# A change to a kernel

A Trainium2 kernel in raw Bass. Each change is traced through the code before it is run; then its result is given, and at the end why.

## The inputs

From the reference program:

~~~python
kernel_name = 'mk_seq_preln_d1_jaxref_r8_70b7c2'
~~~

The reference program's inputs, by name, type and shape:

~~~text
L0_attn_x: float32 [2, 1024, 256]
L0_attn_w_in: float32 [1024, 256]
L0_attn_w_out: float32 [256, 512]
L0_attn_conv_w: float32 [512, 1, 4]
L0_attn_conv_b: float32 [512]
L0_attn_D: float32 [512]
L0_ffn_wq: float32 [256, 2048]
L0_ffn_bq: float32 [2048]
L0_ffn_wk: float32 [256, 2048]
L0_ffn_bk: float32 [2048]
L0_ffn_wv: float32 [256, 2048]
L0_ffn_bv: float32 [2048]
L0_ffn_wo: float32 [2048, 256]
L0_ffn_bo: float32 [256]
L0_ffn_ln1_w: float32 [256]
L0_ffn_ln1_b: float32 [256]
L0_ffn_ln2_w: float32 [256]
L0_ffn_ln2_b: float32 [256]
L0_ffn_w_gate: float32 [256, 4]
L0_ffn_we1: float32 [4, 256, 256]
L0_ffn_be1: float32 [4, 256]
L0_ffn_we2: float32 [4, 256, 256]
L0_ffn_be2: float32 [4, 256]
~~~

## The kernel

This version passes the check below. Parts that the changes do not touch are left out, as marked.

~~~python
from contextlib import ExitStack
import concourse.bass as bass
from concourse import mybir
F32 = mybir.dt.float32
F32R = mybir.dt.float32r
BF16 = mybir.dt.bfloat16
ALU = mybir.AluOpType
ACT = mybir.ActivationFunctionType
AX = mybir.AxisListType
P = 128
BATCH, SEQ, D = 2, 1024, 256
TOK = BATCH * SEQ
DC = D // P
DI = 512
IB = DI // P
TAPS = 4
HEADS, HD = 16, 128
EXPERTS, EI = 4, 256
IC = EI // P
HALF = SEQ // 2
TG = HALF // P
GROUPS = TOK // HALF
QB = SEQ // P
SCALE = float(HD) ** -0.5
EPS = 1e-5
BIG = -1e30
WQK = 4 * P + 2
WOV = D + 1
def scores_width(i):
    return max(256, (i + 1) * P)
def score_banks(i):
    return 1 if scores_width(i) <= 512 else 2
def spread(buf, i):
    nb = score_banks(i)
    return buf[:, 0:nb, 0:scores_width(i) // nb]
def packed(buf, i):
    return buf[:, 0:scores_width(i)].rearrange("p (a n) -> p a n", a=score_banks(i))
CHUNKS = [(i, j, min(4, i + 1 - j)) for i in range(QB) for j in range(0, i + 1, 4)]
NCH = len(CHUNKS)
FIRST_CHUNK = [min(c for c in range(NCH) if CHUNKS[c][0] == i) for i in range(QB)]
LAST_CHUNK = [max(c for c in range(NCH) if CHUNKS[c][0] == i) for i in range(QB)]
CHUNKS_TO_HALF = [LAST_CHUNK[3] + 1, NCH]
PE_STEPS = [
    [("S", 0), ("V", 0)],
    [("S", 1), ("V", 1)],
    [("S", 2)],
    [("S", 3), ("Q", 0)],
    [("T", 0), ("S", 4), ("Q", 1)],
    [("T", 1)],
    [("T", 2), ("S", 5)],
    [("T", 3), ("Q", 2)],
    [("T", 4), ("S", 6)],
    [("O", 0), ("T", 5)],
    [("S", 7), ("W", 0), ("W", 1)],
    [("T", 6)],
    [("Q", 3)],
    [("T", 7)],
    [("O", 1)],
    [("W", 2), ("W", 3)],
]
FOLLOW = {
    "S": [("max", 0), ("exp", 0), ("recip", 1), ("norm", 1)],
    "V": [("v_hi", 0), ("v_lo", 0)],
    "Q": [("q_cos", 0), ("q_swap", 0), ("q_sin", 0), ("q_rope", 1), ("q_hi", 2), ("q_lo", 2)],
# ... lines 65 to 68 left out
MISC = [(op, k) for step in PE_STEPS for op, k in step if op in "VQOW"]
def unit_order():
    order, later = [], [[] for _ in range(len(PE_STEPS) + 4)]
    for n, step in enumerate(PE_STEPS):
        for op, k in step:
            parts = [("C", c) for c in range(FIRST_CHUNK[k], LAST_CHUNK[k] + 1)] if op == "T" else [(op, k)]
            for part, a in parts:
                order.append((part, a))
                for what, lag in FOLLOW[part]:
                    if lag:
                        later[n + lag].append((what, a))
                    else:
                        order.append((what, a))
        order += later[n]
    return order + [x for rest in later[len(PE_STEPS):] for x in rest]
UNIT = unit_order()
def wait(eng, sem, value):
    if not isinstance(value, int) or value > 0:
        eng.wait_ge(sem, value)
def conv_layer(nc, x, w_in_t, w_out_t, conv_par, ln1, ident_d, x2_d, h0_d, h1h, h1l, h1f):
    with ExitStack() as ctx:
        def sb(name, shape, dt=F32):
            return ctx.enter_context(nc.sbuf_tensor(name, shape, dt))
        def pb(name, shape, dt=F32):
            return ctx.enter_context(nc.psum_tensor(name, shape, dt))
        def sem(name):
            return ctx.enter_context(nc.semaphore("a_" + name))
        ident = sb("a_ident", [P, P])
# ... lines 97 to 102 left out
        woh = sb("woh", [P, IB, D], F32R)
        wol = sb("wol", [P, IB, D], F32R)
# ... lines 105 to 122 left out
        ps_t = pb("a_ps_t", [P, DC, HALF])
# ... lines 124 to 136 left out
        norm_done = sem("norm_done")
# ... lines 138 to 307 left out
def attention(nc, w_qk, w_v, w_ov, rope, ident_d, identb_d, mask_d, h1h, h1l, h1f, acc):
    with ExitStack() as ctx:
        def sb(name, shape, dt=F32):
            return ctx.enter_context(nc.sbuf_tensor(name, shape, dt))
        def pb(name, shape, dt=F32):
            return ctx.enter_context(nc.psum_tensor(name, shape, dt))
        def sem(name):
            return ctx.enter_context(nc.semaphore("b_" + name))
        ident = sb("b_ident", [P, P])
        identb = sb("b_identb", [P, P], BF16)
        mask = sb("b_mask", [P, 2 * P], BF16)
# ... lines 319 to 323 left out
        wv = sb("b_wv", [P, DC, P])
        wov = sb("b_wov", [P, WOV])
        woh = sb("b_woh", [P, D], F32R)
        wol = sb("b_wol", [P, D], F32R)
        bv = sb("b_bv", [P, 1])
        qkh = [sb(f"b_qkh{b}", [P, 2, SEQ], F32R) for b in range(BATCH)]
        qkl = [sb(f"b_qkl{b}", [P, 2, SEQ], F32R) for b in range(BATCH)]
        rot = sb("b_rot", [P, 2, HALF])
        swp = sb("b_swp", [P, 2, HALF])
        vh = sb("b_vh", [P, QB, HD], F32R)
        vl = sb("b_vl", [P, QB, HD], F32R)
        prob = [sb(f"b_prob{i}", [P, SEQ]) for i in range(4)]
        pth = [sb(f"b_pth{f}", [P, 4 * f + 4, HALF], F32R) for f in range(2)]
        ptl = [sb(f"b_ptl{f}", [P, 4 * f + 4, HALF], F32R) for f in range(2)]
        oh = [sb(f"b_oh{f}", [P, HALF], F32R) for f in range(2)]
        ol = [sb(f"b_ol{f}", [P, HALF], F32R) for f in range(2)]
        nmax = sb("b_nmax", [P, BATCH, QB])
        rsum = sb("b_rsum", [P, BATCH, QB])
        rinv = sb("b_rinv", [P, BATCH, QB])
        ps_s = [pb(f"b_ps_s{i}", [P, 2, HALF]) for i in range(2)]
        ps_t = pb("b_ps_t", [P, 2, HALF])
        ps_m = pb("b_ps_m", [P, 2, HALF])
        const_loaded = sem("const_loaded")
        qk_loaded = sem("qk_loaded")
        v_loaded = sem("v_loaded")
        ov_loaded = sem("ov_loaded")
        zeroed = sem("zeroed")
        wqk_hi, wqk_lo = sem("wqk_hi"), sem("wqk_lo")
        wo_hi, wo_lo = sem("wo_hi"), sem("wo_lo")
        s_done, max_done, exp_done = sem("s_done"), sem("max_done"), sem("exp_done")
        recip_done, norm_done = sem("recip_done"), sem("norm_done")
        t_done, p_hi, p_lo = sem("t_done"), sem("p_hi"), sem("p_lo")
        q_done, q_cos, q_swap, q_sin = sem("q_done"), sem("q_cos"), sem("q_swap"), sem("q_sin")
        q_rope, q_hi, q_lo = sem("q_rope"), sem("q_hi"), sem("q_lo")
        v_done, v_hi, v_lo = sem("v_done"), sem("v_hi"), sem("v_lo")
        o_done, o_hi, o_lo = sem("o_done"), sem("o_hi"), sem("o_lo")
        w_done, acc_done = sem("w_done"), sem("acc_done")
        EXP0, T0, P0, O0, W0, ACC0 = 2, NCH, 2, 2, 4, 4
        block = ctx.enter_context(nc.Block())
        @block.sync
        def _(sp):
            sp.sem_inc(exp_done, EXP0)
            sp.sem_inc(t_done, T0)
            sp.sem_inc(p_lo, P0)
            sp.sem_inc(o_done, O0)
            sp.sem_inc(w_done, W0)
            sp.sem_inc(acc_done, ACC0)
# ... lines 371 to 377 left out
            with sp.Fori(0, HEADS) as h:
# ... lines 379 to 384 left out
            sp.wait_ge(qk_loaded, 16 * (HEADS + 1))
            sp.wait_ge(ov_loaded, 16 * (HEADS + 1))
            sp.wait_ge(v_loaded, 16 * (HEADS + 1))
        def piece(k):
            return k % 2, k // 2
        @block.gpsimd
        def _(pool):
# ... lines 392 to 407 left out
            with pool.Fori(0, HEADS) as h:
                for b in range(BATCH):
                    for op, k in UNIT:
                        if op == "norm":
                            pool.wait_ge(recip_done, h * 16 + 8 * b + k + 1)
                            row = prob[k % 4][:, 0:(k + 1) * P]
                            nc.gpsimd.tensor_tensor(row, row, rinv[:, b, k:k + 1].to_broadcast([P, (k + 1) * P]),
                                                    ALU.mult).then_inc(norm_done, 1)
                        elif op == "q_sin":
                            sin(k, h * 8 + 4 * b + k + 5)
                        elif op == "q_rope":
                            rotate(k, h * 8 + 4 * b + k + 5)
        @block.scalar
        def _(act):
            def split_qk(n):
                act.wait_ge(qk_loaded, 16 * n)
# ... lines 424 to 427 left out
            def swap(k, n, free):
                which = piece(k)[0]
                act.wait_ge(q_cos, n)
                wait(act, q_rope, free)
                lo, hi = slice(0, HD // 2), slice(HD // 2, HD)
                for to, of in ((lo, hi), (hi, lo)):
                    ins = nc.scalar.activation(swp[to, k % 2, :], ps_m[of, q_bank(k), :], ACT.Identity,
# ... lines 435 to 441 left out
            q_bank = lambda k: k % 2
            split_qk(1)
            for k in range(4):
                swap(k, k + 1, k - 1)
                high(k, k + 1, qkh[0])
            q_bank = lambda k: MISC.index(("Q", k)) % 2
            with act.Fori(0, HEADS) as h:
                for b in range(BATCH):
                    if b == 0:
                        act.wait_ge(ov_loaded, h * 16 + 16)
                        act.wait_ge(w_done, h * 8 + 4)
                        nc.scalar.activation(woh[:], wov[:, 0:D], ACT.Copy).then_inc(wo_hi, 1)
                    else:
                        act.wait_ge(q_done, h * 8 + 8)
                        split_qk(h + 2)
                    for op, k in UNIT:
                        if op == "exp":
                            act.wait_ge(max_done, h * 16 + 8 * b + k + 1)
                            n = LAST_CHUNK[k - 4] + 1 + T0 if k >= 4 else LAST_CHUNK[k + 4] + 1
                            act.wait_ge(t_done, h * (2 * NCH) + NCH * b + n)
                            nc.scalar.activation(packed(prob[k % 4], k), spread(ps_s[k % 2], k), ACT.Exp,
                                                 bias=nmax[:, b, k:k + 1], accum_out=rsum[:, b, k:k + 1]).then_inc(exp_done, 1)
                        elif op == "p_hi":
                            i, j, n = CHUNKS[k]
                            f = i // 4
                            act.wait_ge(t_done, h * (2 * NCH) + NCH * b + k + 1 + T0)
                            act.wait_ge(o_done, h * 4 + 2 * b + f + 1)
                            nc.scalar.activation(pth[f][:, j:j + n, (i % 4) * P:(i % 4 + 1) * P],
                                                 ps_t[:, k % 2, 0:n * P].rearrange("p (n q) -> p n q", n=n),
                                                 ACT.Copy).then_inc(p_hi, 1)
                        elif op == "q_swap":
                            at = h * 8 + 4 * b + k + 5
                            swap(k, at, at - 2)
                        elif op == "q_hi":
                            high(k, h * 8 + 4 * b + k + 5, qkh[1 - b])
                        elif op == "v_hi":
                            act.wait_ge(v_done, h * 4 + 2 * b + k + 1)
                            act.wait_ge(o_done, h * 4 + 2 * b + 2)
                            nc.scalar.activation(vh[:, 4 * k:4 * k + 4, :],
                                                 ps_m[:, MISC.index(("V", k)) % 2, :].rearrange("p (n d) -> p n d", n=4),
                                                 ACT.Copy).then_inc(v_hi, 1)
                        elif op == "o_hi":
                            act.wait_ge(o_done, h * 4 + 2 * b + k + 1 + O0)
                            act.wait_ge(w_done, h * 8 + 4 * b + 2 * k + 2)
                            act.wait_ge(wo_lo, h + 1)
                            nc.scalar.activation(oh[k][:], ps_m[:, MISC.index(("O", k)) % 2, :], ACT.Identity,
                                                 bias=bv[:, 0:1]).then_inc(o_hi, 1)
        @block.vector
        def _(dve):
# ... lines 491 to 517 left out
            with dve.Fori(0, HEADS) as h:
                for b in range(BATCH):
                    if b == 0:
                        dve.wait_ge(wo_hi, h + 1)
                        nc.vector.tensor_tensor(wol[:], wov[:, 0:D], woh[:], ALU.subtract)
                        nc.vector.tensor_copy(bv[:], wov[:, D:D + 1]).then_inc(wo_lo, 1)
                    else:
                        dve.wait_ge(q_swap, h * 8 + 8)
                        split_qk(h + 2)
                        dve.wait_ge(wqk_lo, h + 2)
                    for op, k in UNIT:
                        if op == "max":
                            dve.wait_ge(s_done, h * 16 + 8 * b + k + 1)
                            nc.vector.tensor_reduce(nmax[:, b, k:k + 1], spread(ps_s[k % 2], k), AX.XY, ALU.max,
                                                    negate=True).then_inc(max_done, 1)
                        elif op == "recip":
                            dve.wait_ge(exp_done, h * 16 + 8 * b + k + 1 + EXP0)
                            nc.vector.reciprocal(rinv[:, b, k:k + 1], rsum[:, b, k:k + 1]).then_inc(recip_done, 1)
                        elif op == "p_lo":
                            i, j, n = CHUNKS[k]
                            f, q = i // 4, slice((i % 4) * P, (i % 4 + 1) * P)
                            dve.wait_ge(p_hi, h * (2 * NCH) + NCH * b + k + 1)
                            nc.vector.tensor_tensor(ptl[f][:, j:j + n, q],
                                                    ps_t[:, k % 2, 0:n * P].rearrange("p (n q) -> p n q", n=n),
                                                    pth[f][:, j:j + n, q], ALU.subtract).then_inc(p_lo, 1)
                        elif op == "q_cos":
                            times_cos(k, h * 8 + 4 * b + k + 5, MISC.index(("Q", k)) % 2)
                        elif op == "q_lo":
                            low(k, h * 8 + 4 * b + k + 5, qkh[1 - b], qkl[1 - b])
                        elif op == "v_lo":
                            dve.wait_ge(v_hi, h * 4 + 2 * b + k + 1)
                            nc.vector.tensor_tensor(vl[:, 4 * k:4 * k + 4, :],
                                                    ps_m[:, MISC.index(("V", k)) % 2, :].rearrange("p (n d) -> p n d", n=4),
                                                    vh[:, 4 * k:4 * k + 4, :], ALU.subtract).then_inc(v_lo, 1)
                        elif op == "o_lo":
                            dve.wait_ge(o_hi, h * 4 + 2 * b + k + 1)
                            nc.vector.scalar_tensor_tensor(out=ol[k][:], in0=ps_m[:, MISC.index(("O", k)) % 2, :],
                                                           scalar=bv[:, 0:1], in1=oh[k][:], op0=ALU.add,
                                                           op1=ALU.subtract).then_inc(o_lo, 1)
                        elif op == "acc":
                            dve.wait_ge(w_done, h * 8 + 4 * b + k + 1 + W0)
                            t = b * SEQ + (k // 2) * HALF
                            to = acc[:, k % 2, t:t + HALF]
                            nc.vector.tensor_tensor(to, ps_m[:, MISC.index(("W", k)) % 2, :], to, ALU.add).then_inc(acc_done, 1)
        @block.tensor
        def _(pe):
# ... lines 564 to 571 left out
            def bank_free(m, h, b):
                op, k = MISC[m - 2]
                if m < 2:
                    pe.wait_ge(acc_done, h * 8 + 4 * b + k + 1)
                    pe.wait_ge(q_swap, h * 8 + 4 * b + m + 3)
                elif op == "V":
                    pe.wait_ge(v_lo, h * 4 + 2 * b + k + 1)
                elif op == "Q":
                    pe.wait_ge(q_swap, h * 8 + 4 * b + k + 5)
                elif op == "O":
                    pe.wait_ge(o_lo, h * 4 + 2 * b + k + 1)
                else:
                    pe.wait_ge(acc_done, h * 8 + 4 * b + k + 1 + ACC0)
# ... lines 585 to 591 left out
            with pe.Fori(0, HEADS) as h:
                for b in range(BATCH):
                    for op, k in UNIT:
                        if (op, k) in MISC:
                            m = MISC.index((op, k))
                            bank = m % 2
                        if op == "S":
                            pe.wait_ge(q_lo, h * 8 + 4 * b + (2 if k < 4 else 4))
                            pe.wait_ge(exp_done, h * 16 + 8 * b + k + 1)
                            nb = score_banks(k)
                            w = scores_width(k) // nb
                            q = slice(k * P, (k + 1) * P)
                            for n, (l, r) in enumerate(((qkh, qkh), (qkh, qkl), (qkl, qkh))):
                                for g in range(nb):
                                    nc.tensor.matmul(ps_s[k % 2][:, g, 0:w], l[b][:, 0, q], r[b][:, 1, g * w:(g + 1) * w],
                                                     start=(n == 0), stop=(n == 2 and g < nb - 1))
                            mw = 2 * P if k == 0 else P
                            nc.tensor.matmul(ps_s[k % 2][:, nb - 1, w - mw:w], identb[:], mask[:, 0:mw],
                                             start=False, stop=True).then_inc(s_done, 1)
                        elif op == "C":
                            i, j, n = CHUNKS[k]
                            pe.wait_ge(norm_done, h * 16 + 8 * b + i + 1)
                            pe.wait_ge(p_lo, h * (2 * NCH) + NCH * b + k + 1)
                            for a in range(n):
                                ins = nc.tensor.transpose(ps_t[:, k % 2, a * P:(a + 1) * P],
                                                          prob[i % 4][:, (j + a) * P:(j + a + 1) * P], ident[:])
                            ins.then_inc(t_done, 1)
                        elif op == "V":
                            pe.wait_ge(v_loaded, h * 16 + 16)
                            bank_free(m, h, b)
                            for a in range(4):
                                t = b * SEQ + (4 * k + a) * P
                                for c in range(DC):
                                    ins = nc.tensor.matmul(ps_m[:, bank, a * HD:(a + 1) * HD], h1f[:, c, t:t + P], wv[:, c, :],
                                                           start=(c == 0), stop=(c == DC - 1))
                            ins.then_inc(v_done, 1)
                        elif op == "Q":
                            bank_free(m, h, b)
                            pe.wait_ge(wqk_lo, h + 1 + b)
                            project(k, 1 - b, bank)
                        elif op == "O":
                            bank_free(m, h, b)
                            pe.wait_ge(p_lo, h * (2 * NCH) + NCH * b + CHUNKS_TO_HALF[k] + P0)
                            pe.wait_ge(v_lo, h * 4 + 2 * b + k + 1)
                            last = 4 * k + 3
                            for j in range(last + 1):
                                q0 = min(max(0, j - 4 * k) * P, HALF - 2 * P)
                                for n, (l, r) in enumerate(((vh, pth), (vh, ptl), (vl, pth))):
                                    ins = nc.tensor.matmul(ps_m[:, bank, q0:HALF], l[:, j, :], r[k][:, j, q0:HALF],
                                                           start=(j == 0 and n == 0), stop=(j == last and n == 2))
                            ins.then_inc(o_done, 1)
                        elif op == "W":
                            bank_free(m, h, b)
                            f, d = k // 2, slice((k % 2) * P, (k % 2 + 1) * P)
                            pe.wait_ge(o_lo, h * 4 + 2 * b + f + 1)
                            pe.wait_ge(wo_lo, h + 1)
                            for n, (l, r) in enumerate(((woh, oh), (woh, ol), (wol, oh))):
                                ins = nc.tensor.matmul(ps_m[:, bank, :], l[:, d], r[f][:], start=(n == 0), stop=(n == 2))
                            ins.then_inc(w_done, 1)
def experts(nc, ln2, w_gate, w1, b1, w2, b2, bo, ident_d, x2_d, h0_d, acc, out):
    with ExitStack() as ctx:
        def sb(name, shape, dt=F32):
            return ctx.enter_context(nc.sbuf_tensor(name, shape, dt))
        def pb(name, shape, dt=F32):
            return ctx.enter_context(nc.psum_tensor(name, shape, dt))
        def sem(name):
            return ctx.enter_context(nc.semaphore("c_" + name))
        E = EXPERTS
        TILES = TOK // P
        ident = sb("c_ident", [P, P])
# ... lines 662 to 689 left out
        rest = sb("c_rest", [P, TILES, E])
# ... lines 691 to 722 left out
        HM = E * IC
        OUTS = 1 + E
# ... lines 725 to 952 left out
_CONSTS = ("ident", "identb", "mask", "rope")
def layer(nc, t, x2_d, h0_d, out):
    with ExitStack() as ctx:
        acc = ctx.enter_context(nc.sbuf_tensor("acc", [P, DC, TOK], F32))
        with ExitStack() as held:
            h1f = held.enter_context(nc.sbuf_tensor("h1f", [P, DC, TOK], F32))
            h1h = held.enter_context(nc.sbuf_tensor("h1h", [P, DC, TOK], F32R))
            h1l = held.enter_context(nc.sbuf_tensor("h1l", [P, DC, TOK], F32R))
# ... lines 961 to 963 left out
def kernel(**inputs):
# ... lines 965 to 971 left out
    def head_cols(w, h):
        return w[:, h * HD:(h + 1) * HD].reshape(DC, P, HD).transpose(1, 0, 2).reshape(P, DC * HD)
    heads = [min(h, HEADS - 1) for h in range(HEADS + 1)]
# ... lines 975 to 982 left out
    cos, sin = np.cos(angle), np.sin(angle)
    rope = np.stack([np.concatenate([cos, cos]), np.concatenate([-sin, sin])], 1).astype(np.float32)
    mask = np.where(np.arange(2 * P)[None] <= np.arange(P)[:, None], 0.0, BIG)
# ... lines 986 to 1005 left out
    for name, v in t.items():
        v = np.ascontiguousarray(v)
        arrays[name + "_dram"] = v
        aps[name] = nc.dram_tensor(name + "_dram", v.shape, mybir.dt.from_np(v.dtype), kind="ExternalInput").ap()
    x2_d = nc.dram_tensor("x2_scratch", (TOK, D), F32, kind="Internal").ap()
    h0_d = nc.dram_tensor("h0_scratch", (TOK, D), F32, kind="Internal").ap()
    out = nc.dram_tensor("out_dram", (TOK, D), F32, kind="ExternalOutput").ap()
# ... lines 1013 to 1016 left out
~~~

## The check

Each version is built for the chip and then run in the instruction-level simulator with its race detector on. The run must end, and the outputs must be finite and agree with the reference within bounds. A version can fail by a data race, a semaphore race, a deadlock, NaN or inf, wrong values, a read of memory that it has not written, or a refusal by the build. The simulator fills memory that was never written with NaN and refuses most reads of bytes that still belong to an earlier tile. The race detector takes semaphore waits and drains, with what follows from them, as order. Queue order serves between TensorE's matmuls and transposes, except in the row-tile case below; on another engine it does not order a compute instruction's write after an earlier compute instruction's read, whatever the distance. It also counts as data races, when nothing orders them, two engines on one PSUM bank and 32-partition quadrant, reads included; two matmuls from different row tiles of one tiling mode into one bank and quadrant; and two Pool instructions in which different Q7 cores both read or both write the same 16 partitions, the cores being counted from each operand's start partition. A wait on an engine's compute instruction covers its earlier compute instructions. Most reads of SBUF or PSUM bytes last written under another tensor's name are refused, padding included.

## Change 1, to the kernel above

~~~diff
--- before.py
+++ after.py
@@ -40,48 +40,74 @@
 FIRST_CHUNK = [min(c for c in range(NCH) if CHUNKS[c][0] == i) for i in range(QB)]
 LAST_CHUNK = [max(c for c in range(NCH) if CHUNKS[c][0] == i) for i in range(QB)]
 CHUNKS_TO_HALF = [LAST_CHUNK[3] + 1, NCH]
-PE_STEPS = [
-    [("S", 0), ("V", 0)],
-    [("S", 1), ("V", 1)],
-    [("S", 2)],
-    [("S", 3), ("Q", 0)],
-    [("T", 0), ("S", 4), ("Q", 1)],
-    [("T", 1)],
-    [("T", 2), ("S", 5)],
-    [("T", 3), ("Q", 2)],
-    [("T", 4), ("S", 6)],
-    [("O", 0), ("T", 5)],
-    [("S", 7), ("W", 0), ("W", 1)],
-    [("T", 6)],
-    [("Q", 3)],
-    [("T", 7)],
-    [("O", 1)],
-    [("W", 2), ("W", 3)],
+SLOT_WORK = [
+    [("S", 0, 0), ("T", 6, 1)],
+    [("Q", 0, 0)],
+    [("S", 1, 0), ("T", 7, 1)],
+    [("Q", 1, 0)],
+    [("T", 0, 0), ("S", 2, 0), ("O", 1, 1)],
+    [],
+    [("T", 1, 0), ("S", 3, 0), ("O", 2, 1)],
+    [("V", 0, 0)],
+    [("T", 2, 0), ("S", 4, 0), ("W", 2, 1), ("W", 3, 1)],
+    [("V", 1, 0), ("split_o", 0, 0)],
+    [("T", 3, 0), ("S", 5, 0), ("Q", 2, 0)],
+    [],
+    [("T", 4, 0), ("S", 6, 0), ("O", 0, 0)],
+    [("Q", 3, 0)],
+    [("T", 5, 0), ("S", 7, 0), ("W", 0, 0), ("split_qk", 0, 0)],
+    [("W", 1, 0)],
 ]
+SLOTS = len(SLOT_WORK)
 FOLLOW = {
     "S": [("max", 0), ("exp", 0), ("recip", 1), ("norm", 1)],
     "V": [("v_hi", 0), ("v_lo", 0)],
-    "Q": [("q_cos", 0), ("q_swap", 0), ("q_sin", 0), ("q_rope", 1), ("q_hi", 2), ("q_lo", 2)],
+    "Q": [("q_cos", 0), ("q_swap", 0), ("q_sin", 1), ("q_rope", 1), ("q_hi", 3), ("q_lo", 3)],
     "O": [("o_hi", 0), ("o_lo", 0)],
     "W": [("acc", 0)],
     "C": [("p_hi", 0), ("p_lo", 0)],
 }
-MISC = [(op, k) for step in PE_STEPS for op, k in step if op in "VQOW"]
+MISC = [(op, k) for slot in SLOT_WORK for op, k, _ in slot if op in "VQOW" and (op, k) != ("O", 2)]
+MISC_AGE = {(op, k): age for slot in SLOT_WORK for op, k, age in slot}
+def bank_of(op, k):
+    return MISC.index((op, k)) % 2
 def unit_order():
-    order, later = [], [[] for _ in range(len(PE_STEPS) + 4)]
-    for n, step in enumerate(PE_STEPS):
-        for op, k in step:
+    rows = [[] for _ in range(2 * SLOTS)]
+    for n, slot in enumerate(SLOT_WORK):
+        for op, k, age in slot:
             parts = [("C", c) for c in range(FIRST_CHUNK[k], LAST_CHUNK[k] + 1)] if op == "T" else [(op, k)]
             for part, a in parts:
-                order.append((part, a))
-                for what, lag in FOLLOW[part]:
-                    if lag:
-                        later[n + lag].append((what, a))
-                    else:
-                        order.append((what, a))
-        order += later[n]
-    return order + [x for rest in later[len(PE_STEPS):] for x in rest]
+                rows[n].append((part, a, age))
+                if (part, a) == ("O", 1):
+                    continue
+                for what, lag in FOLLOW.get(part, []):
+                    rows[n + lag].append((what, min(a, 1) if part == "O" else a, age))
+    late = [[(op, k, age + 1) for op, k, age in rows[SLOTS + n]] for n in range(SLOTS)]
+    return [x for n in range(SLOTS) for x in late[n] + rows[n]]
 UNIT = unit_order()
+UNITS = HEADS * BATCH
+class Unit:
+    def __init__(self, n, off):
+        self.n, self.off, self.b = n, off, off % BATCH
+    def count(self, each, k):
+        return self.n * (2 * each) + (self.off * each + k)
+    def head(self, more=0):
+        return self.n + (self.off + more) // BATCH
+def over_units(eng, work):
+    def slots(n, off):
+        for op, k, age in UNIT:
+            last = off - age == UNITS - 1 and isinstance(n, int)
+            if off < age and isinstance(n, int) or off == UNITS and not age:
+                continue
+            if last and op[0] in "Qq" or op == "split_o" and (off - age) % 2 or op == "split_qk" and (off - age) % 2:
+                continue
+            work(op, k, Unit(n, off - age))
+    slots(0, 0)
+    with eng.Fori(0, (UNITS - 2) // 2) as n:
+        slots(n, 1)
+        slots(n, 2)
+    slots(0, UNITS - 1)
+    slots(0, UNITS)
 def wait(eng, sem, value):
     if not isinstance(value, int) or value > 0:
         eng.wait_ge(sem, value)
@@ -358,16 +384,11 @@
         v_done, v_hi, v_lo = sem("v_done"), sem("v_hi"), sem("v_lo")
         o_done, o_hi, o_lo = sem("o_done"), sem("o_hi"), sem("o_lo")
         w_done, acc_done = sem("w_done"), sem("acc_done")
-        EXP0, T0, P0, O0, W0, ACC0 = 2, NCH, 2, 2, 4, 4
         block = ctx.enter_context(nc.Block())
+        def piece(k):
+            return k % 2, k // 2
         @block.sync
         def _(sp):
-            sp.sem_inc(exp_done, EXP0)
-            sp.sem_inc(t_done, T0)
-            sp.sem_inc(p_lo, P0)
-            sp.sem_inc(o_done, O0)
-            sp.sem_inc(w_done, W0)
-            sp.sem_inc(acc_done, ACC0)
             sp.dma_start(wqk[:], w_qk[0]).then_inc(qk_loaded, 16)
             sp.dma_start(cos_sin[:], rope).then_inc(const_loaded, 16)
             sp.dma_start(wv[:], w_v[0].rearrange("p (c n) -> p c n", c=DC)).then_inc(v_loaded, 16)
@@ -375,18 +396,13 @@
             sp.dma_start(ident[:], ident_d).then_inc(const_loaded, 16)
             sp.dma_start(identb[:], identb_d).then_inc(const_loaded, 16)
             sp.dma_start(mask[:], mask_d).then_inc(const_loaded, 16)
-            with sp.Fori(0, HEADS) as h:
+            with sp.Fori(0, HEADS - 1) as h:
                 sp.wait_ge(wqk_lo, h + 1)
                 sp.dma_start(wqk[:], w_qk[h + 1]).then_inc(qk_loaded, 16)
                 sp.wait_ge(wo_lo, h + 1)
                 sp.dma_start(wov[:], w_ov[h + 1]).then_inc(ov_loaded, 16)
                 sp.wait_ge(v_done, h * 4 + 4)
                 sp.dma_start(wv[:], w_v[h + 1].rearrange("p (c n) -> p c n", c=DC)).then_inc(v_loaded, 16)
-            sp.wait_ge(qk_loaded, 16 * (HEADS + 1))
-            sp.wait_ge(ov_loaded, 16 * (HEADS + 1))
-            sp.wait_ge(v_loaded, 16 * (HEADS + 1))
-        def piece(k):
-            return k % 2, k // 2
         @block.gpsimd
         def _(pool):
             nc.gpsimd.memset(acc[:], 0.0).then_inc(zeroed, 1)
@@ -405,33 +421,32 @@
             for k in range(4):
                 sin(k, k + 1)
                 rotate(k, k + 1)
-            with pool.Fori(0, HEADS) as h:
-                for b in range(BATCH):
-                    for op, k in UNIT:
-                        if op == "norm":
-                            pool.wait_ge(recip_done, h * 16 + 8 * b + k + 1)
-                            row = prob[k % 4][:, 0:(k + 1) * P]
-                            nc.gpsimd.tensor_tensor(row, row, rinv[:, b, k:k + 1].to_broadcast([P, (k + 1) * P]),
-                                                    ALU.mult).then_inc(norm_done, 1)
-                        elif op == "q_sin":
-                            sin(k, h * 8 + 4 * b + k + 5)
-                        elif op == "q_rope":
-                            rotate(k, h * 8 + 4 * b + k + 5)
+            def work(op, k, u):
+                if op == "norm":
+                    pool.wait_ge(recip_done, u.count(8, k + 1))
+                    row = prob[k % 4][:, 0:(k + 1) * P]
+                    nc.gpsimd.tensor_tensor(row, row, rinv[:, u.b, k:k + 1].to_broadcast([P, (k + 1) * P]),
+                                            ALU.mult).then_inc(norm_done, 1)
+                elif op == "q_sin":
+                    sin(k, u.count(4, k + 5))
+                elif op == "q_rope":
+                    rotate(k, u.count(4, k + 5))
+            over_units(pool, work)
         @block.scalar
         def _(act):
-            def split_qk(n):
-                act.wait_ge(qk_loaded, 16 * n)
+            def split_qk(loaded):
+                act.wait_ge(qk_loaded, loaded)
                 nc.scalar.activation(wqkh[:, 0:2, :], wqk[:, 0:2 * P].rearrange("p (c n) -> p c n", c=2), ACT.Copy,
                                      scale=SCALE)
                 nc.scalar.activation(wqkh[:, 2:4, :], wqk[:, 2 * P:4 * P].rearrange("p (c n) -> p c n", c=2),
                                      ACT.Copy).then_inc(wqk_hi, 1)
-            def swap(k, n, free):
+            def swap(k, n, bank):
                 which = piece(k)[0]
                 act.wait_ge(q_cos, n)
-                wait(act, q_rope, free)
+                wait(act, q_rope, n - 2)
                 lo, hi = slice(0, HD // 2), slice(HD // 2, HD)
                 for to, of in ((lo, hi), (hi, lo)):
-                    ins = nc.scalar.activation(swp[to, k % 2, :], ps_m[of, q_bank(k), :], ACT.Identity,
+                    ins = nc.scalar.activation(swp[to, k % 2, :], ps_m[of, bank, :], ACT.Identity,
                                                bias=bqk[of, which:which + 1])
                 ins.then_inc(q_swap, 1)
             def high(k, n, dst):
@@ -439,53 +454,45 @@
                 act.wait_ge(q_rope, n)
                 nc.scalar.activation(dst[:, which, half * HALF:(half + 1) * HALF], rot[:, k % 2, :],
                                      ACT.Copy).then_inc(q_hi, 1)
-            q_bank = lambda k: k % 2
-            split_qk(1)
+            split_qk(16)
             for k in range(4):
-                swap(k, k + 1, k - 1)
+                swap(k, k + 1, k % 2)
                 high(k, k + 1, qkh[0])
-            q_bank = lambda k: MISC.index(("Q", k)) % 2
-            with act.Fori(0, HEADS) as h:
-                for b in range(BATCH):
-                    if b == 0:
-                        act.wait_ge(ov_loaded, h * 16 + 16)
-                        act.wait_ge(w_done, h * 8 + 4)
-                        nc.scalar.activation(woh[:], wov[:, 0:D], ACT.Copy).then_inc(wo_hi, 1)
-                    else:
-                        act.wait_ge(q_done, h * 8 + 8)
-                        split_qk(h + 2)
-                    for op, k in UNIT:
-                        if op == "exp":
-                            act.wait_ge(max_done, h * 16 + 8 * b + k + 1)
-                            n = LAST_CHUNK[k - 4] + 1 + T0 if k >= 4 else LAST_CHUNK[k + 4] + 1
-                            act.wait_ge(t_done, h * (2 * NCH) + NCH * b + n)
-                            nc.scalar.activation(packed(prob[k % 4], k), spread(ps_s[k % 2], k), ACT.Exp,
-                                                 bias=nmax[:, b, k:k + 1], accum_out=rsum[:, b, k:k + 1]).then_inc(exp_done, 1)
-                        elif op == "p_hi":
-                            i, j, n = CHUNKS[k]
-                            f = i // 4
-                            act.wait_ge(t_done, h * (2 * NCH) + NCH * b + k + 1 + T0)
-                            act.wait_ge(o_done, h * 4 + 2 * b + f + 1)
-                            nc.scalar.activation(pth[f][:, j:j + n, (i % 4) * P:(i % 4 + 1) * P],
-                                                 ps_t[:, k % 2, 0:n * P].rearrange("p (n q) -> p n q", n=n),
-                                                 ACT.Copy).then_inc(p_hi, 1)
-                        elif op == "q_swap":
-                            at = h * 8 + 4 * b + k + 5
-                            swap(k, at, at - 2)
-                        elif op == "q_hi":
-                            high(k, h * 8 + 4 * b + k + 5, qkh[1 - b])
-                        elif op == "v_hi":
-                            act.wait_ge(v_done, h * 4 + 2 * b + k + 1)
-                            act.wait_ge(o_done, h * 4 + 2 * b + 2)
-                            nc.scalar.activation(vh[:, 4 * k:4 * k + 4, :],
-                                                 ps_m[:, MISC.index(("V", k)) % 2, :].rearrange("p (n d) -> p n d", n=4),
-                                                 ACT.Copy).then_inc(v_hi, 1)
-                        elif op == "o_hi":
-                            act.wait_ge(o_done, h * 4 + 2 * b + k + 1 + O0)
-                            act.wait_ge(w_done, h * 8 + 4 * b + 2 * k + 2)
-                            act.wait_ge(wo_lo, h + 1)
-                            nc.scalar.activation(oh[k][:], ps_m[:, MISC.index(("O", k)) % 2, :], ACT.Identity,
-                                                 bias=bv[:, 0:1]).then_inc(o_hi, 1)
+            def work(op, k, u):
+                if op == "split_o":
+                    act.wait_ge(ov_loaded, u.head() * 16 + 16)
+                    wait(act, w_done, u.count(4, 0))
+                    nc.scalar.activation(woh[:], wov[:, 0:D], ACT.Copy).then_inc(wo_hi, 1)
+                elif op == "split_qk":
+                    act.wait_ge(q_done, u.count(4, 8))
+                    split_qk(u.head(2) * 16 + 16)
+                elif op == "exp":
+                    act.wait_ge(max_done, u.count(8, k + 1))
+                    n = LAST_CHUNK[k - 4] + 1 if k >= 4 else LAST_CHUNK[k + 4] + 1 - NCH
+                    wait(act, t_done, u.count(NCH, n))
+                    nc.scalar.activation(packed(prob[k % 4], k), spread(ps_s[k % 2], k), ACT.Exp,
+                                         bias=nmax[:, u.b, k:k + 1], accum_out=rsum[:, u.b, k:k + 1]).then_inc(exp_done, 1)
+                elif op == "p_hi":
+                    i, j, n = CHUNKS[k]
+                    act.wait_ge(t_done, u.count(NCH, k + 1))
+                    nc.scalar.activation(pth[i // 4][:, j:j + n, (i % 4) * P:(i % 4 + 1) * P],
+                                         ps_t[:, k % 2, 0:n * P].rearrange("p (n q) -> p n q", n=n),
+                                         ACT.Copy).then_inc(p_hi, 1)
+                elif op == "q_swap":
+                    swap(k, u.count(4, k + 5), bank_of("Q", k))
+                elif op == "q_hi":
+                    high(k, u.count(4, k + 5), qkh[1 - u.b])
+                elif op == "v_hi":
+                    act.wait_ge(v_done, u.count(2, k + 1))
+                    nc.scalar.activation(vh[:, 4 * k:4 * k + 4, :],
+                                         ps_m[:, bank_of("V", k), :].rearrange("p (n d) -> p n d", n=4),
+                                         ACT.Copy).then_inc(v_hi, 1)
+                elif op == "o_hi":
+                    act.wait_ge(o_done, u.count(2, k + 1))
+                    act.wait_ge(wo_lo, u.head() + 1)
+                    nc.scalar.activation(oh[k][:], ps_m[:, bank_of("O", k), :], ACT.Identity,
+                                         bias=bv[:, 0:1]).then_inc(o_hi, 1)
+            over_units(act, work)
         @block.vector
         def _(dve):
             def split_qk(n):
@@ -515,50 +522,48 @@
             for k in range(4):
                 times_cos(k, k + 1, k % 2)
                 low(k, k + 1, qkh[0], qkl[0])
-            with dve.Fori(0, HEADS) as h:
-                for b in range(BATCH):
-                    if b == 0:
-                        dve.wait_ge(wo_hi, h + 1)
-                        nc.vector.tensor_tensor(wol[:], wov[:, 0:D], woh[:], ALU.subtract)
-                        nc.vector.tensor_copy(bv[:], wov[:, D:D + 1]).then_inc(wo_lo, 1)
-                    else:
-                        dve.wait_ge(q_swap, h * 8 + 8)
-                        split_qk(h + 2)
-                        dve.wait_ge(wqk_lo, h + 2)
-                    for op, k in UNIT:
-                        if op == "max":
-                            dve.wait_ge(s_done, h * 16 + 8 * b + k + 1)
-                            nc.vector.tensor_reduce(nmax[:, b, k:k + 1], spread(ps_s[k % 2], k), AX.XY, ALU.max,
-                                                    negate=True).then_inc(max_done, 1)
-                        elif op == "recip":
-                            dve.wait_ge(exp_done, h * 16 + 8 * b + k + 1 + EXP0)
-                            nc.vector.reciprocal(rinv[:, b, k:k + 1], rsum[:, b, k:k + 1]).then_inc(recip_done, 1)
-                        elif op == "p_lo":
-                            i, j, n = CHUNKS[k]
-                            f, q = i // 4, slice((i % 4) * P, (i % 4 + 1) * P)
-                            dve.wait_ge(p_hi, h * (2 * NCH) + NCH * b + k + 1)
-                            nc.vector.tensor_tensor(ptl[f][:, j:j + n, q],
-                                                    ps_t[:, k % 2, 0:n * P].rearrange("p (n q) -> p n q", n=n),
-                                                    pth[f][:, j:j + n, q], ALU.subtract).then_inc(p_lo, 1)
-                        elif op == "q_cos":
-                            times_cos(k, h * 8 + 4 * b + k + 5, MISC.index(("Q", k)) % 2)
-                        elif op == "q_lo":
-                            low(k, h * 8 + 4 * b + k + 5, qkh[1 - b], qkl[1 - b])
-                        elif op == "v_lo":
-                            dve.wait_ge(v_hi, h * 4 + 2 * b + k + 1)
-                            nc.vector.tensor_tensor(vl[:, 4 * k:4 * k + 4, :],
-                                                    ps_m[:, MISC.index(("V", k)) % 2, :].rearrange("p (n d) -> p n d", n=4),
-                                                    vh[:, 4 * k:4 * k + 4, :], ALU.subtract).then_inc(v_lo, 1)
-                        elif op == "o_lo":
-                            dve.wait_ge(o_hi, h * 4 + 2 * b + k + 1)
-                            nc.vector.scalar_tensor_tensor(out=ol[k][:], in0=ps_m[:, MISC.index(("O", k)) % 2, :],
-                                                           scalar=bv[:, 0:1], in1=oh[k][:], op0=ALU.add,
-                                                           op1=ALU.subtract).then_inc(o_lo, 1)
-                        elif op == "acc":
-                            dve.wait_ge(w_done, h * 8 + 4 * b + k + 1 + W0)
-                            t = b * SEQ + (k // 2) * HALF
-                            to = acc[:, k % 2, t:t + HALF]
-                            nc.vector.tensor_tensor(to, ps_m[:, MISC.index(("W", k)) % 2, :], to, ALU.add).then_inc(acc_done, 1)
+            def work(op, k, u):
+                if op == "split_o":
+                    dve.wait_ge(wo_hi, u.head() + 1)
+                    nc.vector.tensor_tensor(wol[:], wov[:, 0:D], woh[:], ALU.subtract)
+                    nc.vector.tensor_copy(bv[:], wov[:, D:D + 1]).then_inc(wo_lo, 1)
+                elif op == "split_qk":
+                    dve.wait_ge(q_swap, u.count(4, 8))
+                    split_qk(u.head(2) + 1)
+                    dve.wait_ge(wqk_lo, u.head(2) + 1)
+                elif op == "max":
+                    dve.wait_ge(s_done, u.count(8, k + 1))
+                    nc.vector.tensor_reduce(nmax[:, u.b, k:k + 1], spread(ps_s[k % 2], k), AX.XY, ALU.max,
+                                            negate=True).then_inc(max_done, 1)
+                elif op == "recip":
+                    dve.wait_ge(exp_done, u.count(8, k + 1))
+                    nc.vector.reciprocal(rinv[:, u.b, k:k + 1], rsum[:, u.b, k:k + 1]).then_inc(recip_done, 1)
+                elif op == "p_lo":
+                    i, j, n = CHUNKS[k]
+                    f, q = i // 4, slice((i % 4) * P, (i % 4 + 1) * P)
+                    dve.wait_ge(p_hi, u.count(NCH, k + 1))
+                    nc.vector.tensor_tensor(ptl[f][:, j:j + n, q],
+                                            ps_t[:, k % 2, 0:n * P].rearrange("p (n q) -> p n q", n=n),
+                                            pth[f][:, j:j + n, q], ALU.subtract).then_inc(p_lo, 1)
+                elif op == "q_cos":
+                    times_cos(k, u.count(4, k + 5), bank_of("Q", k))
+                elif op == "q_lo":
+                    low(k, u.count(4, k + 5), qkh[1 - u.b], qkl[1 - u.b])
+                elif op == "v_lo":
+                    dve.wait_ge(v_hi, u.count(2, k + 1))
+                    nc.vector.tensor_tensor(vl[:, 4 * k:4 * k + 4, :],
+                                            ps_m[:, bank_of("V", k), :].rearrange("p (n d) -> p n d", n=4),
+                                            vh[:, 4 * k:4 * k + 4, :], ALU.subtract).then_inc(v_lo, 1)
+                elif op == "o_lo":
+                    dve.wait_ge(o_hi, u.count(2, k + 1))
+                    nc.vector.scalar_tensor_tensor(out=ol[k][:], in0=ps_m[:, bank_of("O", k), :], scalar=bv[:, 0:1],
+                                                   in1=oh[k][:], op0=ALU.add, op1=ALU.subtract).then_inc(o_lo, 1)
+                elif op == "acc":
+                    dve.wait_ge(w_done, u.count(4, k + 1))
+                    t = u.b * SEQ + (k // 2) * HALF
+                    to = acc[:, k % 2, t:t + HALF]
+                    nc.vector.tensor_tensor(to, ps_m[:, bank_of("W", k), :], to, ALU.add).then_inc(acc_done, 1)
+            over_units(dve, work)
         @block.tensor
         def _(pe):
             def project(k, batch, bank):
@@ -569,19 +574,20 @@
                         ins = nc.tensor.matmul(ps_m[:, bank, :], w[:, 2 * which + c, :], r[:, c, t:t + HALF],
                                                start=(q + c == 0), stop=(q == 2 and c == DC - 1))
                 ins.then_inc(q_done, 1)
-            def bank_free(m, h, b):
-                op, k = MISC[m - 2]
-                if m < 2:
-                    pe.wait_ge(acc_done, h * 8 + 4 * b + k + 1)
-                    pe.wait_ge(q_swap, h * 8 + 4 * b + m + 3)
-                elif op == "V":
-                    pe.wait_ge(v_lo, h * 4 + 2 * b + k + 1)
-                elif op == "Q":
-                    pe.wait_ge(q_swap, h * 8 + 4 * b + k + 5)
-                elif op == "O":
-                    pe.wait_ge(o_lo, h * 4 + 2 * b + k + 1)
-                else:
-                    pe.wait_ge(acc_done, h * 8 + 4 * b + k + 1 + ACC0)
+            def bank_free(op, k, u):
+                m, off = MISC.index((op, k)), u.off + MISC_AGE[op, k]
+                while True:
+                    m, off = (m - 2) % len(MISC), off - (m < 2)
+                    before, i = MISC[m]
+                    v = Unit(u.n, off - MISC_AGE[before, i])
+                    if not isinstance(u.n, int):
+                        break
+                    if off < 0:
+                        return
+                    if 0 <= v.off < UNITS - (before == "Q"):
+                        break
+                sem, each, more = {"V": (v_lo, 2, 1), "Q": (q_swap, 4, 5), "O": (o_lo, 2, 1), "W": (acc_done, 4, 1)}[before]
+                pe.wait_ge(sem, v.count(each, i + more))
             pe.wait_ge(wqk_lo, 1)
             for k in range(4):
                 if k >= 2:
@@ -589,65 +595,62 @@
                 project(k, 0, k % 2)
             pe.wait_ge(const_loaded, 16 * 4)
             pe.wait_ge(zeroed, 5)
-            with pe.Fori(0, HEADS) as h:
-                for b in range(BATCH):
-                    for op, k in UNIT:
-                        if (op, k) in MISC:
-                            m = MISC.index((op, k))
-                            bank = m % 2
-                        if op == "S":
-                            pe.wait_ge(q_lo, h * 8 + 4 * b + (2 if k < 4 else 4))
-                            pe.wait_ge(exp_done, h * 16 + 8 * b + k + 1)
-                            nb = score_banks(k)
-                            w = scores_width(k) // nb
-                            q = slice(k * P, (k + 1) * P)
-                            for n, (l, r) in enumerate(((qkh, qkh), (qkh, qkl), (qkl, qkh))):
-                                for g in range(nb):
-                                    nc.tensor.matmul(ps_s[k % 2][:, g, 0:w], l[b][:, 0, q], r[b][:, 1, g * w:(g + 1) * w],
-                                                     start=(n == 0), stop=(n == 2 and g < nb - 1))
-                            mw = 2 * P if k == 0 else P
-                            nc.tensor.matmul(ps_s[k % 2][:, nb - 1, w - mw:w], identb[:], mask[:, 0:mw],
-                                             start=False, stop=True).then_inc(s_done, 1)
-                        elif op == "C":
-                            i, j, n = CHUNKS[k]
-                            pe.wait_ge(norm_done, h * 16 + 8 * b + i + 1)
-                            pe.wait_ge(p_lo, h * (2 * NCH) + NCH * b + k + 1)
-                            for a in range(n):
-                                ins = nc.tensor.transpose(ps_t[:, k % 2, a * P:(a + 1) * P],
-                                                          prob[i % 4][:, (j + a) * P:(j + a + 1) * P], ident[:])
-                            ins.then_inc(t_done, 1)
-                        elif op == "V":
-                            pe.wait_ge(v_loaded, h * 16 + 16)
-                            bank_free(m, h, b)
-                            for a in range(4):
-                                t = b * SEQ + (4 * k + a) * P
-                                for c in range(DC):
-                                    ins = nc.tensor.matmul(ps_m[:, bank, a * HD:(a + 1) * HD], h1f[:, c, t:t + P], wv[:, c, :],
-                                                           start=(c == 0), stop=(c == DC - 1))
-                            ins.then_inc(v_done, 1)
-                        elif op == "Q":
-                            bank_free(m, h, b)
-                            pe.wait_ge(wqk_lo, h + 1 + b)
-                            project(k, 1 - b, bank)
-                        elif op == "O":
-                            bank_free(m, h, b)
-                            pe.wait_ge(p_lo, h * (2 * NCH) + NCH * b + CHUNKS_TO_HALF[k] + P0)
-                            pe.wait_ge(v_lo, h * 4 + 2 * b + k + 1)
-                            last = 4 * k + 3
-                            for j in range(last + 1):
-                                q0 = min(max(0, j - 4 * k) * P, HALF - 2 * P)
-                                for n, (l, r) in enumerate(((vh, pth), (vh, ptl), (vl, pth))):
-                                    ins = nc.tensor.matmul(ps_m[:, bank, q0:HALF], l[:, j, :], r[k][:, j, q0:HALF],
-                                                           start=(j == 0 and n == 0), stop=(j == last and n == 2))
-                            ins.then_inc(o_done, 1)
-                        elif op == "W":
-                            bank_free(m, h, b)
-                            f, d = k // 2, slice((k % 2) * P, (k % 2 + 1) * P)
-                            pe.wait_ge(o_lo, h * 4 + 2 * b + f + 1)
-                            pe.wait_ge(wo_lo, h + 1)
-                            for n, (l, r) in enumerate(((woh, oh), (woh, ol), (wol, oh))):
-                                ins = nc.tensor.matmul(ps_m[:, bank, :], l[:, d], r[f][:], start=(n == 0), stop=(n == 2))
-                            ins.then_inc(w_done, 1)
+            pe.wait_ge(q_swap, 4)
+            def work(op, k, u):
+                if op in ("V", "Q", "O", "W") and (op, k) != ("O", 2):
+                    bank_free(op, k, u)
+                if op == "S":
+                    pe.wait_ge(q_lo, u.count(4, 2 if k < 4 else 4))
+                    wait(pe, exp_done, u.count(8, k - 1))
+                    nb = score_banks(k)
+                    w = scores_width(k) // nb
+                    q = slice(k * P, (k + 1) * P)
+                    for n, (l, r) in enumerate(((qkh, qkh), (qkh, qkl), (qkl, qkh))):
+                        for g in range(nb):
+                            nc.tensor.matmul(ps_s[k % 2][:, g, 0:w], l[u.b][:, 0, q], r[u.b][:, 1, g * w:(g + 1) * w],
+                                             start=(n == 0), stop=(n == 2 and g < nb - 1))
+                    mw = 2 * P if k == 0 else P
+                    nc.tensor.matmul(ps_s[k % 2][:, nb - 1, w - mw:w], identb[:], mask[:, 0:mw],
+                                     start=False, stop=True).then_inc(s_done, 1)
+                elif op == "C":
+                    i, j, n = CHUNKS[k]
+                    pe.wait_ge(norm_done, u.count(8, i + 1))
+                    wait(pe, p_lo, u.count(NCH, k - 1))
+                    for a in range(n):
+                        ins = nc.tensor.transpose(ps_t[:, k % 2, a * P:(a + 1) * P],
+                                                  prob[i % 4][:, (j + a) * P:(j + a + 1) * P], ident[:])
+                    ins.then_inc(t_done, 1)
+                elif op == "V":
+                    pe.wait_ge(v_loaded, u.head() * 16 + 16)
+                    for a in range(4):
+                        t = u.b * SEQ + (4 * k + a) * P
+                        for c in range(DC):
+                            ins = nc.tensor.matmul(ps_m[:, bank_of(op, k), a * HD:(a + 1) * HD], h1f[:, c, t:t + P],
+                                                   wv[:, c, :], start=(c == 0), stop=(c == DC - 1))
+                    ins.then_inc(v_done, 1)
+                elif op == "Q":
+                    pe.wait_ge(wqk_lo, u.head(1) + 1)
+                    project(k, 1 - u.b, bank_of(op, k))
+                elif op == "O":
+                    f = min(k, 1)
+                    pe.wait_ge(p_lo, u.count(NCH, CHUNKS_TO_HALF[f]))
+                    pe.wait_ge(v_lo, u.count(2, f + 1))
+                    last = 4 * f + 3
+                    for j in range(4 if k == 2 else 0, 8 if k == 2 else 4):
+                        q0 = min(max(0, j - 4 * f) * P, HALF - 2 * P)
+                        for n, (l, r) in enumerate(((vh, pth), (vh, ptl), (vl, pth))):
+                            ins = nc.tensor.matmul(ps_m[:, bank_of(op, f), q0:HALF], l[:, j, :], r[f][:, j, q0:HALF],
+                                                   start=(j == 0 and n == 0), stop=(j == last and n == 2))
+                    if k != 1:
+                        ins.then_inc(o_done, 1)
+                elif op == "W":
+                    f, d = k // 2, slice((k % 2) * P, (k % 2 + 1) * P)
+                    pe.wait_ge(o_lo, u.count(2, f + 1))
+                    pe.wait_ge(wo_lo, u.head() + 1)
+                    for n, (l, r) in enumerate(((woh, oh), (woh, ol), (wol, oh))):
+                        ins = nc.tensor.matmul(ps_m[:, bank_of(op, k), :], l[:, d], r[f][:], start=(n == 0), stop=(n == 2))
+                    ins.then_inc(w_done, 1)
+            over_units(pe, work)
 def experts(nc, ln2, w_gate, w1, b1, w2, b2, bo, ident_d, x2_d, h0_d, acc, out):
     with ExitStack() as ctx:
         def sb(name, shape, dt=F32):
@@ -971,7 +974,7 @@
         return v.reshape(chunks, P).T
     def head_cols(w, h):
         return w[:, h * HD:(h + 1) * HD].reshape(DC, P, HD).transpose(1, 0, 2).reshape(P, DC * HD)
-    heads = [min(h, HEADS - 1) for h in range(HEADS + 1)]
+    heads = range(HEADS)
     q_b, k_b, v_b = (per_partition(a[f"ffn_b{n}"], HEADS) for n in "qkv")
     w_qk = np.stack([np.concatenate([head_cols(a["ffn_wq"], h), head_cols(a["ffn_wk"], h), q_b[:, h:h + 1],
                                      k_b[:, h:h + 1]], 1) for h in heads])
~~~

### Trace

1. The diff, in order.
- `PE_STEPS` becomes `SLOT_WORK`: 16 slots of (op, k, age). `FOLLOW` delays q_sin to lag 1 and q_hi/q_lo to lag 3. `MISC`, `bank_of` set the `ps_m` banks.
- `unit_order`, `Unit`, `over_units`: 32 units, with slots(0,0), a loop of 15 trips doing offsets 1 and 2, then 31 and 32.
- The semaphore pre-increments `EXP0` to `ACC0` go.
- SP: `Fori(0, HEADS - 1)`, final waits removed (`qk_loaded`, `ov_loaded`, `v_loaded`).
- Pool, ACT, DVE, PE bodies become `work`. The `o_done` waits of p_hi and v_hi and the `w_done` wait of o_hi go; the splits move to slots 9 and 14.
- `bank_free` walks back through `MISC`. O1 is cut into pieces 1 and 2.
- `heads = range(HEADS)`: 16 weight rows instead of 17.

2. Unit numbering. In the loop, n runs 0..14, offsets 1 and 2 give units 2n+1 and 2n+2, so units 1..30. `count(each, k)` is n·2·each + off·each + k, which is each·unit + k. Age-1 work at offset 1 is off 0, unit 2n, b 0. The static calls give units 0, 31 and the age-1 tail at 32. Every unit is covered once.

3. `ps_m` banks. MISC is Q0, Q1, O1, V0, W2, W3, V1, Q2, O0, Q3, W0, W1: banks alternate 0, 1. Does anything enter bank 0 while O1 is open from slot 4 to 6? V0 in slot 7 is next in MISC and takes bank 1; W2, next in bank 0, waits `o_lo` of O1. T1 and S3 write `ps_t` and `ps_s`. The group stays whole.

4. `bank_free` at the edges. Iteration 0: Q0 steps to off -1 and returns, behind `pe.wait_ge(q_swap, 4)`; V1 skips W2 and O1 (v.off -1) and lands on Q0. Middle: Q0 of unit 1 waits `acc_done` 1, W0 of unit 0. Iteration 31: O1 of unit 30 skips the absent Q0 and waits W0 of unit 30; W1 skips Q3 and Q2 and waits W3 of unit 30. Iteration 32: W3 goes V0, Q1, then W1 of unit 31. Increment orders match the counts: acc W0, W1, W2, W3 per unit; o_lo O0 then O1.

5. `ps_t` and `prob`. NCH is 4 + 8 = 12, even, so bank parity carries over units. C of chunk k waits `p_lo` 12u + k - 1, the chunk two before. T6 and T7 of unit u-1 are in slots 0 and 2, before T0 in slot 4, so global chunk order holds. exp 2 in slot 4 reuses `prob[2]`: needs T6 of u-1, `LAST_CHUNK[6] + 1 - NCH`, issued in slot 0. exp 7 in slot 14 needs T3 from slot 10. No early wait blocks in-order engines here.

6. Removed waits on `pth`, `vh`, `oh`. Can p_hi overwrite `pth[1]` while O1 of the previous unit reads it? T4 is in slot 12, O1 in slots 4 and 6; p_hi waits T4's `t_done`, and that wait covers the earlier TensorE matmuls. v_hi in slot 7 waits `v_done` of V0, issued after O piece 2. o_hi waits the new `o_done`, behind the previous unit's W matmuls. Each removed wait is implied.

7. Scores and Q. S0 of unit 1 waits `exp_done` 7, that is exp 6 of unit 0, the same `ps_s` buffer. S with k < 4 reads pieces 0 and 1, `q_lo` 4u + 2; later ones wait 4u + 4. Q3's q_hi falls in slot 16, hence late slot 0 of the next iteration, and writes half 1, not read by S0 to S3. q_hi's overwrite of `qkh[1 - b]` follows q_done, behind S7 of the previous unit. The bodies of rotate, low, times_cos and sin are left out in part; their inner waits on `rot` are not judged.

8. Split of the output weights. split_o in slot 9 of even units waits `w_done` 4u, W3 in slot 8, and `ov_loaded` 16·head + 16. The greatest head is 15: 256. SP gives one initial load plus 15, also 256. `bv` is rewritten after `wo_hi`, behind O1's o_hi on ACT. That one balances.

9. V weights. Greatest wait is `v_loaded` 16·15 + 16 = 256, and 16 loads are issued. Balanced too.

10. Split of the Q/K weights. ACT runs `act.wait_ge(q_done, u.count(4, 8))`, then `split_qk(u.head(2) * 16 + 16)`, which begins `act.wait_ge(qk_loaded, loaded)`. Unit 0: head(2) = 0 + 2//2 = 1, wait 32; SP's trip h = 0 supplies the second load. Unit 2 (n = 0, off 2): head(2) = 2, wait 48, supplied by h = 1. Unit 28 (n = 13): head(2) = 15, wait 256, supplied by h = 14, SP's last trip.

Unit 30 (n = 14, off 2): head(2) = 14 + 4//2 = 16, wait 272. Is this call skipped? The parity test `(off - age) % 2` is 0. `last` needs `off - age == UNITS - 1` and an integer n; here off is 2 and n is a loop value, and `op[0]` is "s" anyway. It runs.

Supply: the old final wait was `16 * (HEADS + 1)` = 272 with 16 loop loads, so one initial load, the printed `w_qk[0]` DMA. Now `Fori(0, HEADS - 1)` adds 15·16 = 240, total 256. Nothing else printed increments `qk_loaded`; the one line left out of SP's opening sits where the first `ov_loaded` load must be. 272 is never reached. The work needed for Q of unit 30 uses head 15, already split; this seventeenth split has no data and no DMA.

11. Consequence. ACT stops in unit 30, slot 14, after exp 7; DVE stops too, in its own split_qk or on `dve.wait_ge(wqk_lo, u.head(2) + 1)` = 17. PE then stops on `acc_done`, `p_lo` or similar, and Pool on `recip_done`. SP is finished and supplies nothing.

12. Ranking. Steps 3 to 9 close with no race or wrong count before unit 30, within the printed lines. The missing load is certain on every schedule, since it is a plain total of 256 against 272. The forecast is a run that never ends, with ACT holding the unmet wait.

Verdict before the run: it deadlocks (chance of passing: 3 in 100).

### Result

The version deadlocked.

~~~text
DeadlockException: Deadlock detected!
simulate(): machine quiescent with 12 timeline(s) still parked — deadlock:
  The program has branches, so an instruction said to be still to come may never run.
  Core 0: ACT is stuck at I-1692 (Activation, kernel.py:439): b_qk_loaded (Sem131) is 256 and must be >= 272. Everything found on this core that adds to it has run; SP I-1072 (DMACopy, kernel.py:401) is the last in program order.
  Core 0: SP is stuck at I-3397 (EventSemaphore): barrier_Pool_Activation_PE_DVE_SP_release (Sem97) is 0 and must be >= 1. PL I-3400 (EventSemaphore, just before kernel.py:757) would add 4, but comes 14 instructions after I-1267, where PL is stuck; 1 more instruction would add to it.
  Core 0: PL is stuck at I-1267 (TensorTensor, kernel.py:428): b_recip_done (Se
~~~

## Trying a fix

Step 10 of the trace found this fault. The message ties to it: ACT's line gives `b_qk_loaded` 256 against the 272 asked by `split_qk` in unit 30, all adders run. SP's and PL's lines show the stall spreading; the text is cut in PL's. The repair supplies the seventeenth load after SP's loop.

~~~diff
--- before.py
+++ after.py
@@ -404,4 +404,6 @@
                 sp.wait_ge(v_done, h * 4 + 4)
                 sp.dma_start(wv[:], w_v[h + 1].rearrange("p (c n) -> p c n", c=DC)).then_inc(v_loaded, 16)
+            sp.wait_ge(wqk_lo, HEADS)
+            sp.dma_start(wqk[:], w_qk[HEADS - 1]).then_inc(qk_loaded, 16)
         @block.gpsimd
         def _(pool):
~~~

The added load brings `qk_loaded` to 272. It waits for `wqk_lo` 16, given by unit 28's split, so `wqk` is free, and row 15 exists. `split_qk` then needs `q_done` 128: 4 plus 31 units of 4. No projection follows, so the repeated weights change nothing. The other loads balance at 256. The risk is a fault in the last two iterations, or an ordering fault in left-out helpers under the new lags; both look less likely than a pass. Chance of passing: 84 in 100.

The patched version passed the check.

The pass confirms that the seventeenth load completes the count, and the check found no second fault; the patched version was not run on a chip. The patch cures the hang by supplying the missing data. It gives up the saving of that load: one load repeats head 15's weights for a split no projection uses. Skipping unit 30's split on ACT and DVE would also mend it, but this was not tried.

## Why change 1 failed

The rule comes from the code: a wait needs at least as many increments as it asks for. Before the change, `Fori(0, HEADS)` and the padded `heads` gave a load to every split, the surplus last one included.

A chip would hang as well, though this was not run there. The Trainium skill's page on debugging hangs names an unsatisfiable semaphore wait as a usual cause.

The trace in hindsight. The forecast of the trace was right, and step 10 decided it.

Step 11 names the wrong semaphores where it says "PE then stops on `acc_done`, `p_lo` or similar". By the printed waits, PE passes W1, then S0, T6 and S1 of the next iteration. It stops at the first chunk of T7 on `norm_done` 248, because recip 7 of unit 30 comes after DVE's split. The message does show Pool stuck on `recip_done`, as step 11 said.

Where DVE halts inside its own `split_qk` rests on left-out lines. Step 7 left the inner waits of `rotate`, `low`, `times_cos` and `sin` unjudged; the patched version passed with them as they are.

To carry over. When a padded extra load and its loop trip are removed, compare the greatest wait of every consumer, over all loop trips and the calls outside the loop, with the total increments. Work that prefetches for the next head must either keep its load, have a wait that the total increments meet, or be skipped where no head is left. Here that is unit 30, which a guard for unit 31 alone does not cover.
